# Causal multi-head attention layer followed by a top-2 mixture of experts

A Trainium2 kernel in raw Bass, and a series of changes to it. Each change is traced through the code, then its result is given.

The attention phase runs 8 sequences, each as four groups of four heads with eight slots per group, and every engine walks the same slots with its own instruction stream. For group s, `pass1` on TensorE puts scores into the `S1` banks of PSUM and VectorE takes row maxima into `mx`. Two groups later `pass2` recomputes the transposed scores with the maximum subtracted through row `MROW` of `qst`, ScalarE's `exps` writes `probs`, and `pv` multiplies by V. Counting semaphores such as `p1_done`, `red_done`, `p2_done`, `exp_done` and `pv_done` order the engines, and VectorE orders its own dependent steps with `chain`. The projections, layer norms and routing are pieces placed in the same slots, and an expert phase follows.

## The inputs

The reference program's inputs, by name, type and shape:

~~~text
L0_attn_x: float32 [8, 512, 256]
L0_attn_Wq: float32 [256, 256]
L0_attn_bq: float32 [256]
L0_attn_Wk: float32 [256, 256]
L0_attn_bk: float32 [256]
L0_attn_Wv: float32 [256, 256]
L0_attn_bv: float32 [256]
L0_attn_Wo: float32 [256, 256]
L0_attn_bo: float32 [256]
L0_ffn_router_w: float32 [256, 8]
L0_ffn_router_b: float32 [8]
L0_ffn_w_c_fc: float32 [8, 256, 1024]
L0_ffn_b_c_fc: float32 [8, 1, 1024]
L0_ffn_w_gate: float32 [8, 256, 1024]
L0_ffn_b_gate: float32 [8, 1, 1024]
L0_ffn_w_c_proj: float32 [8, 1024, 256]
L0_ffn_b_c_proj: float32 [8, 1, 256]
~~~

## The kernel

This version passes the check below. Parts that the changes do not touch are left out, as marked.

~~~python
import concourse.bass as bass
from concourse import mybir
from contextlib import ExitStack
import numpy as np
F32 = mybir.dt.float32
F32R = mybir.dt.float32r
BF16 = mybir.dt.bfloat16
I32 = mybir.dt.int32
ALU = mybir.AluOpType
ACT = mybir.ActivationFunctionType
AXX = mybir.AxisListType.X
P = 128
BATCH, T, C = 8, 512, 256
TT = T // P
CK = C // P
HEADS, DH = 16, 16
GH = 4
NG = HEADS // GH
NP = 4
ZROW = NP * DH
MROW = ZROW + 1
ROWS = MROW + 1
SLOTS = 8
FILLS = 12
E, K, HID = 8, 2, 1024
CAP = int(1.2 * K * T // E)
EROWS = BATCH * CAP
NSLOT = E * EROWS
HK = HID // P
EPS = 1e-5
MASKED = -1e30
RSQRT_MAGIC = float(0x5F3759DF)
THETA = 10000.0
FIRST_LOAD_AT = ((7, 3, 2), (8, 0, 6))
FIRST_SPLIT_AT = ((8, 0, 1), (8, 0, 3), (8, 1, 3))
LATE_FROM = (2, 2)
COS, SIN = 0, T
IDENT = 2 * T
CAUSAL = IDENT + P
LATER = CAUSAL + P
TRI = LATER + P
RANK = TRI + P
NCONST = RANK + E
def wait(eng, sem, n):
    if isinstance(n, int) and n <= 0:
        return
    eng.wait_ge(sem, n)
def wait_apart(eng, sem, n, passed):
    wait(eng, sem, n)
    if not isinstance(n, int):
        eng.sem_inc(passed, 1)
def there(b, first, last):
    return not isinstance(b, int) or first <= b <= last
def product3(nc, out, pairs):
# ... lines 55 to 59 left out
    def __init__(self, nc, place):
        self.nc, (self.at, self.end) = nc, place
    def skip(self, size):
        self.at += size
    def take(self, name, shape, dt=F32):
        offset = self.at
        self.at += int(np.prod(shape[1:])) * (2 if dt == BF16 else 4)
        assert self.at <= self.end
        return self.nc.alloc_sbuf_tensor_at(name, shape, dt, offset=offset, align_bytes=4)[:]
def set_apart(nc, ctx, name, size):
    place = nc.sbuf_base, nc.sbuf_base + size
    ctx.enter_context(nc.sbuf_tensor(name, [P, size // 4], F32))
    assert nc.sbuf_base == place[1]
    return place
def attention_phase(nc, d, rt, block, outer):
    ctx = ExitStack()
    with ctx:
        def sb(name, shape, dt=F32):
            return ctx.enter_context(nc.sbuf_tensor(name, shape, dt))
        def sem(name):
            rt[name] = outer.enter_context(nc.semaphore(name))
            return rt[name]
        early, late, kept = (Region(nc, rt[name]) for name in ("early", "late", "kept"))
        rope_table = early.take("rope_table", [P, 2 * T])
        cos, sin = rope_table[:, COS:COS + T], rope_table[:, SIN:SIN + T]
        consts = kept.take("consts_sb", [P, NCONST - 2 * T])
        ident = consts[:, IDENT - 2 * T:IDENT - 2 * T + P]
        rank = consts[:, RANK - 2 * T:RANK - 2 * T + E]
        rt["ident"] = ident
        ident_bf = sb("ident_bf", [P, P], BF16)
        causal_bf = sb("causal_bf", [P, P], BF16)
        later_bf = sb("later_bf", [P, P], BF16)
        tri_bf = kept.take("tri_bf", [P, P], BF16)
        ones_bf = kept.take("ones_bf", [P, P], BF16)
        zeros = early.take("zeros", [P, NSLOT * C // P // FILLS])
        wq = [early.take(f"wq_{part}", [P, CK, C], F32R) for part in ("hi", "lo")]
        wk = [early.take(f"wk_{part}", [P, CK, C], F32R) for part in ("hi", "lo")]
        wv = [early.take(f"wv_{part}", [P, CK, C], F32R) for part in ("hi", "lo")]
        wr = kept.take("wr", [P, CK, 32])
        bqk = sb("bqk", [P, 4])
        bv_all = sb("bv_all", [P, C])
# ... lines 101 to 158 left out
        st_zero, st_tok = sem("st_zero"), sem("st_tok")
        made, z_ready = sem("made"), sem("z_ready")
        ld_ones, wr_set = sem("ld_ones"), sem("wr_set")
        p1_done, p2_done, pv_done = sem("p1_done"), sem("p2_done"), sem("pv_done")
        maxT_done, atT_done = sem("maxT_done"), sem("atT_done")
        xT_done, qk_done, v_done = sem("xT_done"), sem("qk_done"), sem("v_done")
        oT_done, o_done, hT_done = sem("oT_done"), sem("o_done"), sem("hT_done")
        lt_done, lg_done, pf_done = sem("lt_done"), sem("lg_done"), sem("pf_done")
        exp_done, negmax_out, pv_out = sem("exp_done"), sem("negmax_out"), sem("pv_out")
        xl_out, w_split = sem("xl_out"), sem("w_split")
        xT_out, qk_out, oT_out, hT_out = sem("xT_out"), sem("qk_out"), sem("oT_out"), sem("hT_out")
        lt_out, ex_done = sem("lt_out"), sem("ex_done")
        red_done, at_out, v_out, v_moved = sem("red_done"), sem("at_out"), sem("v_out"), sem("v_moved")
        o_out, lg_out, pf_out = sem("o_out"), sem("lg_out"), sem("pf_out")
        mv1_done, mv2_done, xn_done, h_done = sem("mv1_done"), sem("mv2_done"), sem("xn_done"), sem("h_done")
        sin_done, rope_done, oh_done, dlt_done, put_done = (sem("sin_done"), sem("rope_done"), sem("oh_done"),
                                                            sem("dlt_done"), sem("put_done"))
        rs1_done, rs2_done = sem("rs1_done"), sem("rs2_done")
        cos_done, hilo_done, xr_done = sem("cos_done"), sem("hilo_done"), sem("xr_done")
# ... lines 178 to 180 left out
        PIECES = {
# ... lines 182 to 189 left out
        Q_AT = ((1, 1), (1, 4), (1, 6), (2, 1))
        FIRST = [at for at in sorted(PIECES) if PIECES[at][0] in "XQV"]
# ... lines 192 to 202 left out
        def freed(b, g, kind, n):
            return {
                "M": (negmax_out, 4 * b + g),
                "A": (at_out, 4 * b + g - 2),
                "X": (xl_out, 2 * b + 2 + n + 1),
                "Q": (qk_out, 4 * b + 4 + n + 1),
                "V": (v_out, 2 * b + 2 + n + 1),
                "T": (oT_out, 2 * b - 2 + n + 1),
                "O": (o_out, 2 * b - 2 + n + 1),
                "H": (hT_out, 2 * (b - 2) + n + 1),
                "L": (lt_out, b - 2 + 1),
                "R": (lg_out, b - 2 + 1),
                "F": (pf_out, b - 2 + 1),
            }[kind]
# ... lines 217 to 222 left out
                k = at - back
                bb = b if k >= 0 else b - 1
                gg, uu = keys[k % len(keys)]
                kind, n = PIECES[gg, uu]
                if (not isinstance(bb, int) or bb >= -1) and piece_there(bb, gg, kind):
                    if isinstance(bb, int) and bb == -1 and kind not in "XQV":
                        continue
                    return freed(bb, gg, kind, n)
            return None
        def before_late(b):
            return [(g, u) for g in range(NG) for u in range(SLOTS)
                    if not (isinstance(b, int) and b == BATCH) or (g, u) < LATE_FROM]
        @block.sync
        def _(sp):
            def load_x(b):
                wait(sp, xn_done, b)
                sp.dma_start(x_in[:], d["x"][bass.ts(b, T), :].rearrange("(t p) c -> p t c", p=P)).then_inc(ld_x, 16)
            def store_hilo(b, n):
                wait(sp, hilo_done, 4 * b + n + 1)
                dst = rt["qk"][b, n % 2, :, bass.ts(n // 2, P), :]
                sp.dma_start(dst.rearrange("h p t -> p h t"), hilo[:, n].bitcast(F32)).then_inc(st_hilo[n // 2], 16)
            def load_stack(b, g):
                wait_apart(sp, st_hilo[g // 2], 32 * (b + 1), sp_passed)
                wait_apart(sp, p2_done, 16 * (4 * b + g - 3), sp_passed)
                group = bass.ts(g, GH * DH)
                for i in range(2):
                    q = rt["qk"][b, 0, :, group, :].rearrange("c (d h) t -> d c (h t)", h=GH)
                    k = rt["qk"][b, 1, i, group, :].rearrange("(d c h) t -> d c (h t)", h=GH, c=1)\
                        .to_broadcast([DH, 2, GH * T])
                    for stack, src in ((qst, q), (kst, k)):
                        rows = stack[2 * DH * i:2 * DH * (i + 1), g].rearrange("r h t -> r (h t)").bitcast(F32)
                        sp.dma_start(rows, src).then_inc(ld_stack[g], 16)
            def send_max(b, g):
                s = 4 * b + g
                wait(sp, negmax_out, s)
                wait(sp, p2_done, 16 * (s - 4))
                sp.dma_start(qst[MROW:MROW + 1, (g - 1) % 4].bitcast(F32), negmax[:, (g - 1) % 2, :].bitcast(F32))\
                    .then_inc(ld_max, 16)
            def body_slot(b, g, u):
                if isinstance(b, int) and (b, g, u) in FIRST_LOAD_AT:
                    rt["load_first_weights"](sp, FIRST_LOAD_AT.index((b, g, u)))
                if u == 0 and g == 0 and there(b, 1, 6):
                    load_x(b + 1)
                if u == 0 and g < 3 and there(b, 1, 7):
                    load_stack(b, g + 1)
                if u == 0 and g == 3 and there(b, 0, 6):
                    load_stack(b + 1, 0)
                if u == 1 and piece_there(b, g, "M"):
                    send_max(b, g)
                if (g, u) == (1, 4) and there(b, 1, 8):
                    wait(sp, o_out, 2 * (b - 1))
                    sp.dma_start(xr[:], d["x"][bass.ts(b - 1, T), :].rearrange("(t p) c -> p t c", p=P))\
                        .then_inc(ld_xr, 16)
                if (g, u) in ((1, 7), (2, 2), (2, 4), (3, 1)) and there(b, 0, 6):
                    store_hilo(b + 1, ((1, 7), (2, 2), (2, 4), (3, 1)).index((g, u)))
                if (g, u) == (3, 4) and there(b, 1, 8):
                    wait(sp, o_out, 2 * b)
                    sp.dma_start(rt["x1"][bass.ts(b - 1, T), :].rearrange("(t p) c -> p t c", p=P), x1[:])\
                        .then_inc(st_x1, 16)
            def body(b):
                for g, u in before_late(b):
                    body_slot(b, g, u)
            load_x(0)
            sp.dma_start(consts[:], d["consts"][:, 2 * T:]).then_inc(ld_const, 16)
            sp.dma_start(rope_table, d["consts"][:, 0:2 * T]).then_inc(ld_w, 16)
            for w_sb, name in ((raw_q, "wqT"), (raw_k, "wkT"), (raw_v, "wvT"), (wo, "woT")):
                sp.dma_start(w_sb[:], d[name].rearrange("(k p) n -> p k n", p=P)).then_inc(ld_w, 16)
# ... lines 290 to 304 left out
        def _(pe):
            mm = nc.tensor.matmul
            def pass1(b, g, u):
                s = 4 * b + g
                i, pr = u // 2, u % 2
                if u == 0:
                    wait(pe, ld_stack[g], 64 * (b + 1))
                wait(pe, red_done, 8 * s + u - 1)
                width = max(2 * P, P * (i + 1))
                for hh in range(2):
                    h, bank = 2 * pr + hh, ps[:, S1 + 2 * (u % 2) + hh, :]
                    mm(bank[:, 0:width], qst[0:MROW, g, h, bass.ts(i, P)], kst[0:MROW, g, h, 0:width],
                       start=True, stop=False)
                    last = mm(bank[:, bass.ts(i, P)], ident_bf[:], causal_bf[:], start=False, stop=True)
                last.then_inc(p1_done, 1)
            def pass2(t, g, u):
                j, pr = u // 2, u % 2
                if u == 0:
                    wait(pe, ld_max, 16 * (t + 1))
                q0 = min(P * j, T - 2 * P)
                for hh in range(2):
                    h, n = 2 * pr + hh, 2 * u + hh
                    wait(pe, exp_done, 16 * t + n - 1)
                    mm(ps[:, S2 + hh, 0:T - q0], kst[0:ROWS, g, h, bass.ts(j, P)], qst[0:ROWS, g, h, q0:T],
                       start=True, stop=False)
                    mm(ps[:, S2 + hh, P * j - q0:P * (j + 1) - q0], ident_bf[:], later_bf[:], start=False, stop=True)\
                        .then_inc(p2_done, 1)
            def pv(t, bt, g, j):
                wait(pe, exp_done, 16 * t + 4 * j + 4)
                if j == 0:
                    wait(pe, pv_out, t)
                    if g == 0:
                        wait(pe, v_moved, bt + 1)
                for h in range(GH):
                    last = mm(pvb[32 * h:32 * h + 32, P * j:T], v_sb[:, j, GH * g + h, :], probs[:, j % 2, h, P * j:T],
                              start=(j == 0), stop=(j == TT - 1))
                last.then_inc(pv_done, 1)
            def turn(dst, src_of, n):
                for k in range(n):
                    last = nc.tensor.transpose(dst[:, bass.ts(k, P)], src_of(k), ident)
                return last
            def piece(b, g, u):
# ... lines 347 to 353 left out
                if kind == "M":
                    wait(pe, red_done, 8 * s)
                    for i in range(TT):
                        last = nc.tensor.transpose(misc[0:GH, bass.ts(i, P)], mx[:, (g - 1) % 2, i, :], ident)
                    last.then_inc(maxT_done, 1)
                elif kind == "A":
                    wait(pe, pv_out, s - 2)
                    turn(misc, lambda k: pv_sb[:, bass.ts(k, P)], TT).then_inc(atT_done, 1)
                elif kind == "X":
                    wait(pe, xn_done, b + 2)
                    turn(misc, lambda k: xn[:, k, bass.ts(n, P)], TT).then_inc(xT_done, 1)
                elif kind == "Q":
                    wait(pe, xl_out, 2 * (b + 2))
                    product3(nc, misc, [([w[:, c, bass.ts(n // 2, P)] for w in (wq, wk)[n % 2]], [x[:, c, :] for x in xnT])
                                   for c in range(CK)]).then_inc(qk_done, 1)
                elif kind == "V":
                    for k in range(2):
                        last = product3(nc, misc[:, bass.ts(k, C)],
                                       [([x[:, c, bass.ts(2 * n + k, P)] for x in xnT], [w[:, c, :] for w in wv])
                                        for c in range(CK)])
                    last.then_inc(v_done, 1)
                elif kind == "T":
                    wait(pe, at_out, 4 * b)
                    turn(misc, lambda k: attn[:, k, bass.ts(n, P)], TT).then_inc(oT_done, 1)
                elif kind == "O":
                    wait(pe, oT_out, 2 * b)
                    for k in range(2):
                        for c in range(CK):
                            last = mm(misc[:, bass.ts(k, C)], attnT[:, c, bass.ts(2 * n + k, P)], wo[:, c, :],
                                      start=(c == 0), stop=(c == CK - 1))
                    last.then_inc(o_done, 1)
                elif kind == "H":
                    wait(pe, h_done, b - 1)
                    turn(misc, lambda k: hn[:, k, bass.ts(n, P)], TT).then_inc(hT_done, 1)
                elif kind == "L":
                    wait(pe, hT_out, 2 * (b - 1))
                    for c in range(CK):
                        for k in range(TT):
                            last = mm(misc[32 * k:32 * k + 32, 0:P], wr[:, c, :], hT[:, c, bass.ts(k, P)],
                                      start=(c == 0), stop=(c == CK - 1))
                    last.then_inc(lt_done, 1)
                elif kind == "R":
                    wait(pe, lt_out, b - 1)
                    turn(misc, lambda k: lgT[:], 1).then_inc(lg_done, 1)
                elif kind == "F":
# ... lines 399 to 407 left out
                    for j in range(TT):
                        last = mm(out[:, :, 1, :], ones_bf[:],
                                  onehot_bf[:, j, 0:1, :].to_broadcast([P, TT, E]), start=False, stop=(j == TT - 1))
                    last.then_inc(pf_done, 1)
            def body(b):
                for g in range(4):
                    s = 4 * b + g
                    for u in range(SLOTS):
                        if (g, u) not in before_late(b):
                            continue
                        if there(b, 0, 7):
                            pass1(b, g, u)
                        if not isinstance(b, int) or 0 <= s - 2 <= 31:
                            pass2(s - 2, (g - 2) % 4, u)
                        if u in (3, 5, 7) and (not isinstance(b, int) or 0 <= s - 2 <= 31):
                            pv(s - 2, b - (g < 2), (g - 2) % 4, (u - 3) // 2)
                        if u == 1 and (not isinstance(b, int) or 0 <= s - 3 <= 31):
                            pv(s - 3, b - (g < 3), (g - 3) % 4, 3)
                        if (g, u) in PIECES:
                            piece(b, g, u)
            pe.wait_ge(ld_const, 16)
            pe.wait_ge(ld_w, 16 * 13)
            for g, u in FIRST:
                if PIECES[g, u] == ("Q", 0):
                    pe.wait_ge(w_split, 3)
                piece(-1, g, u)
            pe.wait_ge(made, 5)
            pe.wait_ge(ld_ones, 32)
            body(0)
            body(1)
            with pe.Fori(2, 7) as b:
                body(b)
            body(7)
            body(8)
            rt["late_slot"]["pe"] = piece
        @block.scalar
        def _(act):
            A = nc.scalar.activation
            def exps(t, u):
                j, pr = u // 2, u % 2
                q0 = min(P * j, T - 2 * P)
                for hh in range(2):
                    wait(act, p2_done, 16 * t + 2 * u + hh + 1)
                    if pr == 0 and hh == 0:
                        wait(act, pv_done, 4 * t + j - 1)
                    A(probs[:, j % 2, 2 * pr + hh, P * j:T], ps[:, S2 + hh, P * j - q0:T - q0], ACT.Exp,
                      scale=float(DH) ** -0.5).then_inc(exp_done, 1)
            def max_out(b, g):
                s = 4 * b + g
                wait(act, maxT_done, s)
                wait(act, p2_done, 16 * (s - 3) + 1)
                A(negmax[:, (g - 1) % 2, :], misc[0:GH, :], ACT.Copy, scale=-1.0).then_inc(negmax_out, 1)
            def body_slot(b, g, u):
                s = 4 * b + g
                if u == 1 and piece_there(b, g, "M"):
                    max_out(b, g)
                if u == 2 and (not isinstance(b, int) or 0 <= s - 3 <= 31):
                    wait(act, pv_done, 4 * (s - 2))
                    wait(act, atT_done, s - 3)
                    A(pv_sb[:], pvb, ACT.Copy).then_inc(pv_out, 1)
# ... lines 468 to 492 left out
                if (g, u) == (1, 4) and there(b, 2, 9):
                    wait(act, dlt_done, b - 1)
                    A(ex[:], dlt[:], ACT.Exp).then_inc(ex_done, 1)
                if not isinstance(b, int) or 0 <= s - 2 <= 31:
                    exps(s - 2, u)
            def body(b):
                for g, u in before_late(b):
                    body_slot(b, g, u)
            for n in range(CK):
                act.dma_start(bqk[:, n:n + 1], d["bq"][bass.ts(n, P)].rearrange("(p a) -> p a", a=1)).then_inc(ld_w, 16)
                act.dma_start(bqk[:, 2 + n:3 + n], d["bk"][bass.ts(n, P)].rearrange("(p a) -> p a", a=1))\
                    .then_inc(ld_w, 16)
# ... lines 505 to 521 left out
        def _(dve):
            V = nc.vector
            count = [0]
            def settle(steps_per_body, b, k, ins):
                ins.then_inc(dve_step, 1)
                dve.wait_ge(dve_step, (count[0] + k) if isinstance(b, int) else (count[0] + (b - 2) * steps_per_body + k))
            class Chain:
                def __init__(self, b):
                    self.b, self.k = b, 0
                def __call__(self, ins):
                    self.k += 1
                    settle(DVE_STEPS, self.b, self.k, ins)
            def layer_stats(chain, src, stats, mv, done):
                for k in range(TT):
                    ins = V.bn_stats(stats[:, k, :], src[:, k, :])
                chain(ins)
                if not isinstance(chain.b, int):
                    dve.sem_inc(dve_passed, 1)
                for k in range(TT):
                    ins = V.bn_aggr(mv[:, k, :], stats[:, k, :])
                ins.then_inc(done, 1)
            def normalise(dst, src, mv, rs, done):
                for k in range(TT):
                    ins = V.tensor_scalar(dst[:, k, :], src[:, k, :], mv[:, k, 0:1], rs[:, 1, k:k + 1],
                                          ALU.subtract, ALU.mult)
                ins.then_inc(done, 1)
            def choose(chain, b, k, src):
                chain(V.reduce_max(top[:, k, :], src, AXX))
# ... lines 550 to 554 left out
            def route(chain, b, part):
                if part == 0:
                    wait(dve, lg_done, b - 1)
                    V.tensor_tensor(logits[:], misc[:, 0:P].rearrange("p (t r) -> p t r", t=TT)[:, :, 0:E],
                                    rb_all[:].unsqueeze(1).to_broadcast([P, TT, E]), ALU.add).then_inc(lg_out, 1)
                    return
                if part == 1:
# ... lines 562 to 591 left out
            def body_slot(chain, b, g, u):
# ... lines 593 to 609 left out
                if (g, u) in ((2, 5), (3, 0)) and there(b, -1, 6):
# ... lines 611 to 613 left out
                    V.tensor_tensor(v_next[:, 2 * n:2 * n + 2, :], bank_of(b, 2, 4 + 3 * n).rearrange("p (k c) -> p k c", k=2),
                                    bv_all[:].unsqueeze(1).to_broadcast([P, 2, C]), ALU.add).then_inc(v_out, 1)
                if (g, u) in ((3, 2), (3, 3)) and piece_there(b, g, "O"):
                    n = u - 2
# ... lines 618 to 620 left out
                    V.tensor_tensor(x1[:, 2 * n:2 * n + 2, :], misc.rearrange("p (k c) -> p k c", k=2),
                                    xr[:, 2 * n:2 * n + 2, :], ALU.add).then_inc(o_out, 1)
                if (g, u) == (1, 6) and there(b, 2, 9):
                    slots(chain, b, 0)
                if (g, u) in ((0, 6), (1, 1), (1, 2)) and there(b, 2, 9):
                    route(chain, b, ((0, 6), (1, 1), (1, 2)).index((g, u)))
                if there(b, 0, 7):
                    wait(dve, p1_done, 8 * s + u + 1)
                    if u == 0:
                        wait(dve, maxT_done, s - 1)
                    i, pr = u // 2, u % 2
                    V.reduce_max(mx[:, g % 2, i, 2 * pr:2 * pr + 2],
                                 ps[:, S1 + 2 * (u % 2):S1 + 2 * (u % 2) + 2, 0:P * (i + 1)], AXX)\
                        .then_inc(red_done, 1)
                if (g, u) == (0, 0) and there(b, -1, 6):
                    wait(dve, ld_x, 16 * (b + 2))
                    layer_stats(chain, x_in, stats1, mv1, mv1_done)
                if (g, u) == (0, 5) and there(b, -1, 6):
                    wait(dve, rs1_done, b + 2)
                    wait(dve, xT_done, 2 * (b + 1))
                    normalise(xn, x_in, mv1, rs1, xn_done)
                if (g, u) == (2, 6) and there(b, 2, 9):
                    probabilities(chain, b)
# ... lines 644 to 657 left out
                if (g, u) == (2, 2) and there(b, 0, 7):
                    wait(dve, v_out, 2 * (b + 1))
                    wait(dve, pv_done, 16 * b)
                    V.tensor_copy(v_sb[:, :, :, 0:DH],
                                  v_next[:].rearrange("p t (h r) -> p t h r", h=HEADS)).then_inc(v_moved, 1)
# ... lines 663 to 670 left out
            def body(b):
                chain = Chain(b)
                for g, u in before_late(b):
                    body_slot(chain, b, g, u)
                    if isinstance(b, int) and (b, g, u) in FIRST_SPLIT_AT:
                        rt["split_first_hi"](dve, FIRST_SPLIT_AT.index((b, g, u)))
                return chain if not there(b, -1, 7) else chain.k
            DVE_STEPS = 4 + 1 + 1 + 11 + 4 + 6 + 4
            chain = Chain(0)
            V.memset(wr[:], 0.0).then_inc(wr_set, 1)
            body_slot(chain, -1, 0, 0)
            chain(V.memset(v_sb[:], 1.0))
            V.memset(ones_bf[:], 1.0).then_inc(made, 1)
            chain(V.memset(base[:], float(E * EROWS)))
            dve.wait_ge(ld_const, 16)
            body_slot(chain, -1, 0, 5)
            dve.wait_ge(ld_w, 16 * 13)
            V.tensor_copy(ident_bf[:], ident).then_inc(made, 1)
            V.tensor_copy(causal_bf[:], consts[:, CAUSAL - 2 * T:CAUSAL - 2 * T + P]).then_inc(made, 1)
            V.tensor_copy(later_bf[:], consts[:, LATER - 2 * T:LATER - 2 * T + P]).then_inc(made, 1)
            V.tensor_copy(tri_bf[:], consts[:, TRI - 2 * T:TRI - 2 * T + P]).then_inc(made, 1)
            for raw_w, w in ((raw_q, wq), (raw_k, wk), (raw_v, wv)):
                chain(V.tensor_copy(w[0], raw_w))
                V.tensor_tensor(w[1], raw_w, w[0].bitcast(F32), ALU.subtract).then_inc(w_split, 1)
            for g, u in ((0, 7), (1, 0), (1, 3), (1, 4), (1, 6), (1, 7), (2, 0), (2, 1), (2, 5), (2, 7), (3, 0)):
                body_slot(chain, -1, g, u)
            count[0] += chain.k
            count[0] += body(0)
            count[0] += body(1)
# ... lines 700 to 707 left out
        def _(pool):
            G = nc.gpsimd
            def rsqrt(before, mv, rs, done, newton_step):
                k = [0]
                def step(ins):
                    k[0] += 1
                    ins.then_inc(newton_step, 1)
                    wait_apart(pool, newton_step, NEWTON * before + k[0], pool_passed)
                v, y, a = rs[:, 0, :], rs[:, 1, :], rs[:, 2, :]
# ... lines 717 to 725 left out
            SCATTER_AT = ((2, 1), (2, 3), (2, 4), (2, 6))
            NEWTON = 13
            def body_slot(b, g, u):
                s = 4 * b + g
                if (g, u) == (0, 1) and there(b, -1, 6):
                    wait(pool, mv1_done, b + 2)
                    wait_apart(pool, xn_done, b + 1, pool_passed)
                    rsqrt(b + 1, mv1, rs1, rs1_done, newton1)
                if (g, u) == (3, 4) and there(b, 1, 8):
                    wait(pool, mv2_done, b)
                    wait_apart(pool, h_done, b - 1, pool_passed)
                    rsqrt(b - 1, mv2, rs2, rs2_done, newton2)
                if (g, u - 1) in Q_AT and there(b, -1, 6):
                    n = Q_AT.index((g, u - 1))
                    wait(pool, qk_out, 4 * b + 4 + n + 1)
                    wait(pool, rope_done, 4 * b + 4 + n - 1)
                    G.tensor_tensor(rope_c[:, n % 2, :], qk_b[:, n % 2, :], cos, ALU.mult).then_inc(cos_done, 1)
                if (g, u) in ((1, 5), (2, 0), (2, 2), (2, 7)) and there(b, -1, 6):
                    n = ((1, 5), (2, 0), (2, 2), (2, 7)).index((g, u))
                    wait(pool, rope_done, 4 * b + 4 + n + 1)
                    wait_apart(pool, st_hilo[n // 2], 32 * (b + 1), pool_passed)
                    G.tensor_scalar(hilo[:, n, 0, :], rope_s[:, n % 2, :], 1.0, 0.0, ALU.mult, ALU.add)\
                        .then_inc(hilo_half, 1)
                    pool.wait_ge(hilo_half, 4 * b + 4 + n + 1)
                    G.tensor_tensor(hilo[:, n, 1, :], rope_s[:, n % 2, :], hilo[:, n, 0, :].bitcast(F32),
                                    ALU.subtract).then_inc(hilo_done, 1)
                if (g, u) == (2, 1) and there(b, 1, 8):
                    wait(pool, ld_xr, 16 * b)
                    G.tensor_tensor(xr[:], xr[:], bo_all[:].unsqueeze(1).to_broadcast([P, TT, C]), ALU.add)\
                        .then_inc(xr_done, 1)
                if (g, u) in SCATTER_AT and there(b, 2, 9):
                    for n in range(2):
                        scatter(b, 2 * SCATTER_AT.index((g, u)) + n)
            def scatter(b, n):
                if n == 0:
                    wait_apart(pool, put_done, b - 1, pool_passed)
                G.indirect_dma_start(out=rt["tok"], out_offset=bass.IndirectOffsetOnAxis(ap=put_at[:, n:n + 1], axis=0),
                                     in_=hn[:, n // K, :], in_offset=None, bounds_check=NSLOT - 1, oob_is_err=False)\
                    .then_inc(st_tok, 16)
            def fill(n):
                flat = rt["tok"].rearrange("n c -> (n c)").rearrange("(p x) -> p x", p=P)
                pool.wait_ge(z_ready, 1)
                pool.dma_start(flat[:, bass.ts(n, zeros.shape[1])], zeros[:]).then_inc(st_zero, 16)
            def body(b):
                for n, (g, u) in enumerate(before_late(b)):
                    body_slot(b, g, u)
                    if isinstance(b, int) and b < 2 and n % 5 == 3 and n < 30:
                        fill(6 * b + n // 5)
                    if isinstance(b, int) and (b, g, u) in FIRST_SPLIT_AT:
                        rt["split_first_lo"](pool, FIRST_SPLIT_AT.index((b, g, u)))
            pool.dma_start(kst[ZROW:ROWS].rearrange("r g h t -> r (g h t)"),
                          d["rows"][1:2].bitcast(F32R).to_broadcast([2, NG * GH * T])).then_inc(ld_ones, 16)
            pool.dma_start(qst[ZROW:MROW].rearrange("r g h t -> r (g h t)"), d["rows"][0:1].bitcast(F32R))\
                .then_inc(ld_ones, 16)
# ... lines 780 to 790 left out
def channel_order(a):
    return a.reshape(*a.shape[:-1], NG, GH, DH).swapaxes(-1, -2).reshape(a.shape)
# ... lines 793 to 807 left out
def first_weights(nc, d, rt, outer):
    def sem(name):
        rt[name] = outer.enter_context(nc.semaphore(name))
        return rt[name]
# ... lines 812 to 841 left out
LATE_SLOTS = {
# ... lines 843 to 851 left out
def expert_phase(nc, d, rt, block):
    FULL = 3 * P
    BLK = ((0, FULL), (FULL, FULL), (2 * FULL, EROWS - 2 * FULL))
    WMAX = BLK[2][1]
    RING = 12
    NT = tuple(-(-w // P) for _, w in BLK)
    TB = (0, NT[0], NT[0] + NT[1])
    NTE = sum(NT)
    OB = 5
    WP = 2 * HID // 8
    ctx = ExitStack()
    with ctx:
        def sb(name, shape, dt=F32):
            return ctx.enter_context(nc.sbuf_tensor(name, shape, dt))
        def sem(name):
            return ctx.enter_context(nc.semaphore(name))
# ... lines 868 to 884 left out
        FC, GATE, TURN, PROJ = 0, 2, 4, 6
# ... lines 886 to 894 left out
        LAST = E - 1
        NB = TT * K
# ... lines 897 to 933 left out
        def _(sp):
# ... lines 935 to 942 left out
            def load_bias(e, epar):
                sp.dma_start(b_proj[:, epar, :], d["bp"][e].to_broadcast([P, C])).then_inc(ld_bp[epar], 16)
            def store(e, n):
                for k, size in tiles(n):
# ... lines 947 to 949 left out
            def body(half, par):
                e = 2 * half + par
                for n in range(3):
                    e2, n2 = step_of(e, n + 1)
                    last_rows = isinstance(e, int) and (e, n) == (0, 1)
                    if real(e2) and not last_rows:
                        if not (isinstance(e, int) and 3 * e + n < 1):
                            sp.wait_ge(turned, 2 * (3 * e + n))
                        load_rows(e2, n2, side(par, n + 1))
                    if real(e + 1):
                        sp.wait_ge(w_ready, 3 * e + n + 2)
                        rt["load_weights"](sp, e + 1, n, 1 - par)
                    e0, n0 = step_of(e, n - 1)
                    if real(e0):
                        store(e0, n0)
                    late_slots("sp", e, 8 * n + HK - 1)
                    if last_rows:
                        sp.wait_ge(turned, 2)
                        sp.wait_ge(rt["st_tok"], 16 * NB * BATCH)
                        load_rows(e2, n2, side(par, n + 1))
                    if n == 0 and real(e + 1):
                        load_bias(e + 1, 1 - par)
            sp.wait_ge(rt["pv_done"], 4 * NG * BATCH)
            sp.wait_ge(rt["h_done"], BATCH - 1)
            load_rows(0, 0, 0)
# ... lines 975 to 985 left out
        def _(pe):
            mm = nc.tensor.matmul
            def turn(e, half, epar, n, c):
# ... lines 989 to 995 left out
                for k, size in tiles(n):
                    last = nc.tensor.transpose(ps[:, TURN + c, P * k:P * k + size], rows[0:size, par, k, bass.ts(c, P)],
                                               ident[0:size, 0:size])
                last.then_inc(turned, 1)
            def up(e, n, par, hc):
                width, sd = BLK[n][1], side(par, n)
# ... lines 1002 to 1029 left out
            def body(half, par):
                e = 2 * half + par
                for n in range(3):
                    for hc in range(HK):
                        up(e, n, par, hc)
                        e0, n0 = step_of(e, n - 1)
                        if hc == 2 and real(e0):
                            project(e0, n0, par if n else 1 - par)
                        e2, n2 = step_of(e, n + 1)
                        half2, par2 = (half, par) if n < 2 else (half + par, 1 - par)
                        for c in turns(e, n, hc, 2, 5):
                            turn(e2, half2, par2, n2, c)
                        late_slots("pe", e, 8 * n + hc)
# ... lines 1043 to 1049 left out
        def split_in(eng, e, n, par, c, high):
# ... lines 1051 to 1053 left out
            if high:
                eng.wait_ge(turned, k + 1)
                nc.scalar.activation(xh[:, par, c, 0:width], src, ACT.Copy).then_inc(xh_done, 1)
            else:
                eng.wait_ge(xh_done, k + 1)
# ... lines 1059 to 1061 left out
        def _(act):
            A = nc.scalar.activation
            def silu(e, n, hc):
# ... lines 1065 to 1070 left out
                if not (isinstance(e, int) and u < 2):
                    act.wait_ge(al_done, u - 1)
                A(hid[:, hc % 2, 0:width], gated[:, hc % 2, 0:width], ACT.Silu).then_inc(hid_done, 1)
            def body(half, par):
                e = 2 * half + par
                for n in range(3):
                    width = BLK[n][1]
                    for hc in range(HK):
                        u = 8 * (3 * e + n) + hc
                        wait_apart(act, fc_done, u + 1, act_passed)
                        if not (isinstance(e, int) and u < 2):
                            wait_apart(act, gated_done, u - 1, act_passed)
                        A(fc[:, hc % 2, 0:width], ps[:, FC + hc % 2, 0:width], ACT.Identity,
                          bias=b_fc[:, e, hc:hc + 1]).then_inc(fc_out, 1)
                        silu(e, n, hc - 1)
                        e2, n2 = step_of(e, n + 1)
                        for c in turns(e, n, hc, 3, 6):
                            split_in(act, e2, n2, side(par, n + 1), c, True)
                        late_slots("act", e, 8 * n + hc)
# ... lines 1090 to 1110 left out
        def _(dve):
            V = nc.vector
            def hid_hi(e, n, hc):
# ... lines 1114 to 1121 left out
                dve.wait_ge(hid_done, u + 1)
                V.tensor_copy(ah[:, (8 * n + hc) % RING, 0:width], hid[:, hc % 2, 0:width]).then_inc(ah_done, 1)
            def hid_lo(n, hc):
                u = 8 * (3 * LAST + n) + hc
# ... lines 1126 to 1131 left out
            def combine(b):
                dve.wait_ge(gathered[b % len(got)], 16 * NB * (b // len(got) + 1))
                dve.wait_ge(ld_y[b % 4], 16 * (b // 4 + 1))
                for k, done in ((0, first_sum), (1, summed)):
                    for t in range(TT):
                        col = b * NB + K * t + k
                        ins = V.scalar_tensor_tensor(y[b % 4][:, t, :], got[b % len(got)][:, K * t + k, :],
                                                     rt["prob"][:, col:col + 1], y[b % 4][:, t, :], ALU.mult, ALU.add)
                    ins.then_inc(done, 1)
                    if k == 0:
                        dve.wait_ge(first_sum, b + 1)
            def tiles_out(e, half, n, par):
                if n == 0:
                    dve.wait_ge(ld_bp[par], 16 * half + 16)
                for k, size in tiles(n):
# ... lines 1147 to 1150 left out
                    V.tensor_tensor(o_sb[0:size, q % OB, :], ps[0:size, PROJ + q % 2, 0:C], b_proj[0:size, par, :],
                                    ALU.add).then_inc(tile_out, 1)
            def body(half, par):
                e = 2 * half + par
                for n in range(3):
                    width = BLK[n][1]
                    for hc in range(HK):
                        u = 8 * (3 * e + n) + hc
                        dve.wait_ge(gate_done, u + 1)
                        dve.wait_ge(fc_out, u + 1)
                        if not (isinstance(e, int) and u < 2):
                            dve.wait_ge(hid_done, u - 1)
                        V.scalar_tensor_tensor(gated[:, hc % 2, 0:width], ps[:, GATE + hc % 2, 0:width],
                                               b_gate[:, e, hc:hc + 1], fc[:, hc % 2, 0:width],
                                               ALU.add, ALU.mult).then_inc(gated_done, 1)
                        hid_hi(e, n, hc - 1)
                        if isinstance(e, int) and e == LAST and 8 * n + hc > 8:
                            hid_lo(n, hc - 1)
                        e0, n0 = step_of(e, n - 1)
                        if hc == 2 and real(e0):
                            tiles_out(e0, half if n else half - (1 - par), n0, par if n else 1 - par)
                        e2, n2 = step_of(e, n + 1)
                        for c in turns(e, n, hc, 4, 7):
                            split_in(dve, e2, n2, side(par, n + 1), c, False)
                        late_slots("dve", e, 8 * n + hc)
# ... lines 1176 to 1186 left out
        def _(pool):
            G = nc.gpsimd
# ... lines 1189 to 1197 left out
            def body(half, par):
                e = 2 * half + par
                for n in range(3 if real(e + 1) else 1):
                    for hc in range(HK):
# ... lines 1202 to 1204 left out
                        if ahead:
                            if isinstance(e, int) and e == 0:
                                if (n, hc) == (0, 0):
                                    pool.wait_ge(rt["pv_done"], 4 * NG * BATCH)
                                if (n, hc) == (1, 0):
                                    pool.wait_ge(rt["o_out"], 2 * BATCH)
# ... lines 1211 to 1226 left out
                        if ahead:
# ... lines 1228 to 1230 left out
                            if hc == HK - 1:
                                ins.then_inc(w_ready, 1)
                        late_slots("pool", e, 8 * n + hc)
            def stored(q):
                pool.wait_ge(st_o[q % OB], 16 * (NTE // OB * LAST + q // OB + 1))
            def gather(b):
# ... lines 1237 to 1240 left out
                for n in range(NB):
                    G.indirect_dma_start(
                        out=got[buf][:, n, :], out_offset=None, in_=rt["o"][0:there_now],
                        in_offset=bass.IndirectOffsetOnAxis(ap=rt["slot"][:, b * NB + n:b * NB + n + 1], axis=0),
                        bounds_check=there_now - 1, oob_is_err=False).then_inc(gathered[buf], 16)
            late_slots("pool", 0, -1)
            experts(pool, body)
# ... lines 1248 to 1261 left out
def build(nc, d):
    ctx = ExitStack()
    with ctx:
        def dram(name, shape):
            return nc.dram_tensor(name, shape, F32, kind="Internal").ap()
        rt = {
# ... lines 1268 to 1271 left out
            "slot": ctx.enter_context(nc.sbuf_tensor("slot_all", [P, BATCH * TT * K], I32)),
            "prob": ctx.enter_context(nc.sbuf_tensor("prob_all", [P, BATCH * TT * K], F32)),
# ... lines 1274 to 1276 left out
            "ps": ctx.enter_context(nc.psum_tensor("ps", [P, 8, T], F32)),
# ... lines 1278 to 1283 left out
def kernel(**inputs):
# ... lines 1285 to 1288 left out
    def attn(name):
        return _np.asarray(inputs["L0_attn_" + name])
    def ffn(name):
        return _np.asarray(inputs["L0_ffn_" + name])
# ... lines 1293 to 1307 left out
    d = {k[3:]: nc.dram_tensor(k, v.shape, _mybir.dt.from_np(v.dtype), kind="ExternalInput").ap()
         for k, v in arrays.items()}
    d["out"] = nc.dram_tensor("out_rows", [BATCH * T, C], F32, kind="ExternalOutput").ap()
# ... lines 1311 to 1314 left out
~~~

## The check

Each version is built for the chip and then run in the instruction-level simulator with its race detector on. The run must end, and the outputs must be finite and agree with the reference within bounds. A version can fail by a data race (a PSUM bank conflict among them), a semaphore race, a deadlock, NaN or inf, wrong values, a read of memory that it has not written, or a refusal by the build. The simulator fills memory that was never written with NaN and refuses most reads of bytes that still belong to an earlier tile.

## Change 1, to the kernel above

~~~diff
--- before.py
+++ after.py
@@ -86,9 +86,8 @@
         ident = consts[:, IDENT - 2 * T:IDENT - 2 * T + P]
         rank = consts[:, RANK - 2 * T:RANK - 2 * T + E]
         rt["ident"] = ident
-        ident_bf = sb("ident_bf", [P, P], BF16)
-        causal_bf = sb("causal_bf", [P, P], BF16)
-        later_bf = sb("later_bf", [P, P], BF16)
+        causal_row = sb("causal_row", [P, T])
+        masked = sb("masked", [P, 2, T], BF16)
         tri_bf = kept.take("tri_bf", [P, P], BF16)
         ones_bf = kept.take("ones_bf", [P, P], BF16)
         zeros = early.take("zeros", [P, NSLOT * C // P // FILLS])
@@ -165,6 +164,7 @@
         oT_done, o_done, hT_done = sem("oT_done"), sem("o_done"), sem("hT_done")
         lt_done, lg_done, pf_done = sem("lt_done"), sem("lg_done"), sem("pf_done")
         exp_done, negmax_out, pv_out = sem("exp_done"), sem("negmax_out"), sem("pv_out")
+        cut_done = sem("cut_done")
         xl_out, w_split = sem("xl_out"), sem("w_split")
         xT_out, qk_out, oT_out, hT_out = sem("xT_out"), sem("qk_out"), sem("oT_out"), sem("hT_out")
         lt_out, ex_done = sem("lt_out"), sem("ex_done")
@@ -313,9 +313,8 @@
                 width = max(2 * P, P * (i + 1))
                 for hh in range(2):
                     h, bank = 2 * pr + hh, ps[:, S1 + 2 * (u % 2) + hh, :]
-                    mm(bank[:, 0:width], qst[0:MROW, g, h, bass.ts(i, P)], kst[0:MROW, g, h, 0:width],
-                       start=True, stop=False)
-                    last = mm(bank[:, bass.ts(i, P)], ident_bf[:], causal_bf[:], start=False, stop=True)
+                    last = mm(bank[:, 0:width], qst[0:MROW, g, h, bass.ts(i, P)], kst[0:MROW, g, h, 0:width],
+                              start=True, stop=True)
                 last.then_inc(p1_done, 1)
             def pass2(t, g, u):
                 j, pr = u // 2, u % 2
@@ -326,11 +325,9 @@
                     h, n = 2 * pr + hh, 2 * u + hh
                     wait(pe, exp_done, 16 * t + n - 1)
                     mm(ps[:, S2 + hh, 0:T - q0], kst[0:ROWS, g, h, bass.ts(j, P)], qst[0:ROWS, g, h, q0:T],
-                       start=True, stop=False)
-                    mm(ps[:, S2 + hh, P * j - q0:P * (j + 1) - q0], ident_bf[:], later_bf[:], start=False, stop=True)\
-                        .then_inc(p2_done, 1)
+                       start=True, stop=True).then_inc(p2_done, 1)
             def pv(t, bt, g, j):
-                wait(pe, exp_done, 16 * t + 4 * j + 4)
+                wait(pe, cut_done, 4 * t + j + 1)
                 if j == 0:
                     wait(pe, pv_out, t)
                     if g == 0:
@@ -431,7 +428,7 @@
                 if PIECES[g, u] == ("Q", 0):
                     pe.wait_ge(w_split, 3)
                 piece(-1, g, u)
-            pe.wait_ge(made, 5)
+            pe.wait_ge(made, 3)
             pe.wait_ge(ld_ones, 32)
             body(0)
             body(1)
@@ -629,9 +626,12 @@
                     if u == 0:
                         wait(dve, maxT_done, s - 1)
                     i, pr = u // 2, u % 2
-                    V.reduce_max(mx[:, g % 2, i, 2 * pr:2 * pr + 2],
-                                 ps[:, S1 + 2 * (u % 2):S1 + 2 * (u % 2) + 2, 0:P * (i + 1)], AXX)\
-                        .then_inc(red_done, 1)
+                    width = P * (i + 1)
+                    for hh in range(2):
+                        ins = V.tensor_tensor_reduce(masked[:, hh, 0:width], ps[:, S1 + 2 * (u % 2) + hh, 0:width],
+                                                     causal_row[:, T - width:T], 1.0, -3e38, ALU.add, ALU.max,
+                                                     mx[:, g % 2, i, 2 * pr + hh:2 * pr + hh + 1])
+                    ins.then_inc(red_done, 1)
                 if (g, u) == (0, 0) and there(b, -1, 6):
                     wait(dve, ld_x, 16 * (b + 2))
                     layer_stats(chain, x_in, stats1, mv1, mv1_done)
@@ -685,9 +685,8 @@
             dve.wait_ge(ld_const, 16)
             body_slot(chain, -1, 0, 5)
             dve.wait_ge(ld_w, 16 * 13)
-            V.tensor_copy(ident_bf[:], ident).then_inc(made, 1)
-            V.tensor_copy(causal_bf[:], consts[:, CAUSAL - 2 * T:CAUSAL - 2 * T + P]).then_inc(made, 1)
-            V.tensor_copy(later_bf[:], consts[:, LATER - 2 * T:LATER - 2 * T + P]).then_inc(made, 1)
+            V.memset(causal_row[:, 0:T - P], 0.0)
+            V.tensor_copy(causal_row[:, T - P:T], consts[:, CAUSAL - 2 * T:CAUSAL - 2 * T + P]).then_inc(made, 1)
             V.tensor_copy(tri_bf[:], consts[:, TRI - 2 * T:TRI - 2 * T + P]).then_inc(made, 1)
             for raw_w, w in ((raw_q, wq), (raw_k, wk), (raw_v, wv)):
                 chain(V.tensor_copy(w[0], raw_w))
@@ -756,6 +755,13 @@
                 if (g, u) in SCATTER_AT and there(b, 2, 9):
                     for n in range(2):
                         scatter(b, 2 * SCATTER_AT.index((g, u)) + n)
+                if u % 2 == 1 and (not isinstance(b, int) or 0 <= s - 2 <= 31):
+                    cut(s - 2, u // 2)
+            def cut(t, j):
+                wait(pool, exp_done, 16 * t + 4 * j + 4)
+                G.affine_select(probs[:, j % 2, :, bass.ts(j, P)], probs[:, j % 2, :, bass.ts(j, P)],
+                                [[0, GH], [1, P]], ALU.is_ge, 0.0, base=0, channel_multiplier=-1)\
+                    .then_inc(cut_done, 1)
             def scatter(b, n):
                 if n == 0:
                     wait_apart(pool, put_done, b - 1, pool_passed)
~~~

The causal mask leaves TensorE: VectorE adds `causal_row` to the scores while taking the row maxima, and GpSimd's `cut` zeroes the masked entries of `probs` after the exponentials. Two things are to be checked: whether `cut_done` orders every `pv` read of `probs` behind its `cut` with no cycle of waits through GpSimd's slots, and whether `mx` bounds every score that `cut` keeps.

`cut(t, j)` waits for `exp_done` at `16 * t + 4 * j + 4` and raises `cut_done` once, in order of t and j, so `pv`'s count `4 * t + j + 1` names its own block. Those exponentials need `pv_done` at `4 * t + j - 1`, which is `pv(t, j - 2)` and so `cut(t, j - 2)`, four slots earlier on GpSimd. These waits run only backwards.

`mx` takes its maximum after `causal_row` is added over all `P * (i + 1)` keys, so it bounds every kept score. It does not bound the masked scores that `exps` now exponentiates, a second fault, but `exps` starts only at s = 2.

`masked` is indexed by `hh` alone, so every slot rewrites the first 128 columns of both halves. At s = 0, slot 0 is settled by the `chain` in `layer_stats`. Slot 2 waits for `p1_done` 3, and its `pass1` waited for `red_done` 1, which is slot 0. Nothing printed orders slot 1's write of `masked[:, 0, 0:width]` before slot 2's: a data race. No printed line reads `masked`, so a chip would lose no value.

Verdict: it fails with a data race.

Result: the version failed with a data race.

~~~text
RaceCondition: Single-core race (core 0)
WRITE(masked) without proper synchronization with prior op WRITE(masked) which is DVE instruction #54, but this WRITE is only synchronized with DVE instructions through #49.
Prior Instruction I-3771 : DVE TENSOR_TENSOR_REDUCE_ADD_MAX wait:S[p1_done]>=2 out=[dt.bfloat16@masked_set:[[1024, 128], [1, 128]], dt.float32@mx_set+2:[[32, 128], [1, 1]]] in=[dt.float32@ps_set+1024:[[4096, 128], [1, 128]], dt.float32@causal_row_set+384:[[512, 128], [1, 128]], -300000000000000000000000000000000000000, 1] isa_opcode=174 verify=True op_name=TENSOR_TENSOR_REDUCE_ADD_MAX rd1_en=True subdim=0 shape=CustomDveShape.TTSS imm2=0.0 row=1 perf_max=0 stateful=False 
[cut]
~~~

## Change 2, to the kernel above

~~~diff
--- before.py
+++ after.py
@@ -86,9 +86,8 @@
         ident = consts[:, IDENT - 2 * T:IDENT - 2 * T + P]
         rank = consts[:, RANK - 2 * T:RANK - 2 * T + E]
         rt["ident"] = ident
-        ident_bf = sb("ident_bf", [P, P], BF16)
-        causal_bf = sb("causal_bf", [P, P], BF16)
-        later_bf = sb("later_bf", [P, P], BF16)
+        causal_row = sb("causal_row", [P, T])
+        masked = sb("masked", [P, 2, T], BF16)
         tri_bf = kept.take("tri_bf", [P, P], BF16)
         ones_bf = kept.take("ones_bf", [P, P], BF16)
         zeros = early.take("zeros", [P, NSLOT * C // P // FILLS])
@@ -165,6 +164,7 @@
         oT_done, o_done, hT_done = sem("oT_done"), sem("o_done"), sem("hT_done")
         lt_done, lg_done, pf_done = sem("lt_done"), sem("lg_done"), sem("pf_done")
         exp_done, negmax_out, pv_out = sem("exp_done"), sem("negmax_out"), sem("pv_out")
+        cut_done = sem("cut_done")
         xl_out, w_split = sem("xl_out"), sem("w_split")
         xT_out, qk_out, oT_out, hT_out = sem("xT_out"), sem("qk_out"), sem("oT_out"), sem("hT_out")
         lt_out, ex_done = sem("lt_out"), sem("ex_done")
@@ -229,6 +229,13 @@
                         continue
                     return freed(bb, gg, kind, n)
             return None
+        PAIRED, TILES2 = 4, 12
+        def tiles2(t, u, hh):
+            return TILES2 * t + (2 * u + hh + 1 if u < PAIRED else PAIRED + u + 1)
+        def scores1(u, width):
+            if width > 2 * P:
+                return [ps[:, S1 + 2 * (u % 2) + hh, 0:width] for hh in range(2)]
+            return [ps[:, S1 + 2 * (u % 2), width * hh:width * (hh + 1)] for hh in range(2)]
         def before_late(b):
             return [(g, u) for g in range(NG) for u in range(SLOTS)
                     if not (isinstance(b, int) and b == BATCH) or (g, u) < LATE_FROM]
@@ -243,7 +250,7 @@
                 sp.dma_start(dst.rearrange("h p t -> p h t"), hilo[:, n].bitcast(F32)).then_inc(st_hilo[n // 2], 16)
             def load_stack(b, g):
                 wait_apart(sp, st_hilo[g // 2], 32 * (b + 1), sp_passed)
-                wait_apart(sp, p2_done, 16 * (4 * b + g - 3), sp_passed)
+                wait_apart(sp, p2_done, TILES2 * (4 * b + g - 3), sp_passed)
                 group = bass.ts(g, GH * DH)
                 for i in range(2):
                     q = rt["qk"][b, 0, :, group, :].rearrange("c (d h) t -> d c (h t)", h=GH)
@@ -313,9 +320,8 @@
                 width = max(2 * P, P * (i + 1))
                 for hh in range(2):
                     h, bank = 2 * pr + hh, ps[:, S1 + 2 * (u % 2) + hh, :]
-                    mm(bank[:, 0:width], qst[0:MROW, g, h, bass.ts(i, P)], kst[0:MROW, g, h, 0:width],
-                       start=True, stop=False)
-                    last = mm(bank[:, bass.ts(i, P)], ident_bf[:], causal_bf[:], start=False, stop=True)
+                    last = mm(bank[:, 0:width], qst[0:MROW, g, h, bass.ts(i, P)], kst[0:MROW, g, h, 0:width],
+                              start=True, stop=True)
                 last.then_inc(p1_done, 1)
             def pass2(t, g, u):
                 j, pr = u // 2, u % 2
@@ -326,11 +332,9 @@
                     h, n = 2 * pr + hh, 2 * u + hh
                     wait(pe, exp_done, 16 * t + n - 1)
                     mm(ps[:, S2 + hh, 0:T - q0], kst[0:ROWS, g, h, bass.ts(j, P)], qst[0:ROWS, g, h, q0:T],
-                       start=True, stop=False)
-                    mm(ps[:, S2 + hh, P * j - q0:P * (j + 1) - q0], ident_bf[:], later_bf[:], start=False, stop=True)\
-                        .then_inc(p2_done, 1)
+                       start=True, stop=True).then_inc(p2_done, 1)
             def pv(t, bt, g, j):
-                wait(pe, exp_done, 16 * t + 4 * j + 4)
+                wait(pe, cut_done, 4 * t + j + 1)
                 if j == 0:
                     wait(pe, pv_out, t)
                     if g == 0:
@@ -431,7 +435,7 @@
                 if PIECES[g, u] == ("Q", 0):
                     pe.wait_ge(w_split, 3)
                 piece(-1, g, u)
-            pe.wait_ge(made, 5)
+            pe.wait_ge(made, 3)
             pe.wait_ge(ld_ones, 32)
             body(0)
             body(1)
@@ -629,9 +633,12 @@
                     if u == 0:
                         wait(dve, maxT_done, s - 1)
                     i, pr = u // 2, u % 2
-                    V.reduce_max(mx[:, g % 2, i, 2 * pr:2 * pr + 2],
-                                 ps[:, S1 + 2 * (u % 2):S1 + 2 * (u % 2) + 2, 0:P * (i + 1)], AXX)\
-                        .then_inc(red_done, 1)
+                    width = P * (i + 1)
+                    for hh in range(2):
+                        ins = V.tensor_tensor_reduce(masked[:, hh, 0:width], ps[:, S1 + 2 * (u % 2) + hh, 0:width],
+                                                     causal_row[:, T - width:T], 1.0, -3e38, ALU.add, ALU.max,
+                                                     mx[:, g % 2, i, 2 * pr + hh:2 * pr + hh + 1])
+                    ins.then_inc(red_done, 1)
                 if (g, u) == (0, 0) and there(b, -1, 6):
                     wait(dve, ld_x, 16 * (b + 2))
                     layer_stats(chain, x_in, stats1, mv1, mv1_done)
@@ -685,9 +692,8 @@
             dve.wait_ge(ld_const, 16)
             body_slot(chain, -1, 0, 5)
             dve.wait_ge(ld_w, 16 * 13)
-            V.tensor_copy(ident_bf[:], ident).then_inc(made, 1)
-            V.tensor_copy(causal_bf[:], consts[:, CAUSAL - 2 * T:CAUSAL - 2 * T + P]).then_inc(made, 1)
-            V.tensor_copy(later_bf[:], consts[:, LATER - 2 * T:LATER - 2 * T + P]).then_inc(made, 1)
+            V.memset(causal_row[:, 0:T - P], 0.0)
+            V.tensor_copy(causal_row[:, T - P:T], consts[:, CAUSAL - 2 * T:CAUSAL - 2 * T + P]).then_inc(made, 1)
             V.tensor_copy(tri_bf[:], consts[:, TRI - 2 * T:TRI - 2 * T + P]).then_inc(made, 1)
             for raw_w, w in ((raw_q, wq), (raw_k, wk), (raw_v, wv)):
                 chain(V.tensor_copy(w[0], raw_w))
@@ -756,6 +762,13 @@
                 if (g, u) in SCATTER_AT and there(b, 2, 9):
                     for n in range(2):
                         scatter(b, 2 * SCATTER_AT.index((g, u)) + n)
+                if u % 2 == 1 and (not isinstance(b, int) or 0 <= s - 2 <= 31):
+                    cut(s - 2, u // 2)
+            def cut(t, j):
+                wait(pool, exp_done, 16 * t + 4 * j + 4)
+                G.affine_select(probs[:, j % 2, :, bass.ts(j, P)], probs[:, j % 2, :, bass.ts(j, P)],
+                                [[0, GH], [1, P]], ALU.is_ge, 0.0, base=0, channel_multiplier=-1)\
+                    .then_inc(cut_done, 1)
             def scatter(b, n):
                 if n == 0:
                     wait_apart(pool, put_done, b - 1, pool_passed)
~~~

Masking moves to a VectorE add into `masked` and a GpSimd `cut` on `probs`, and `load_stack` counts `p2_done` in units of `TILES2`. Two things are to be checked: whether `load_stack`'s threshold matches the increments that `pass2` makes per group before `qst` and `kst` are reloaded, and whether `pv` reads each `probs` block only after `cut` has zeroed its masked entries.

`pass2` raises `p2_done` once for each of 8 slots and 2 heads, 16 per group. `load_stack(1, 0)` waits for `TILES2 * 1`, 12, so it may overwrite group 0 of `qst` and `kst` while slots 6 and 7 of t = 0 still have to read them. This is a fault, but no `pass2` runs before s = 2.

`cut` raises `cut_done` once per block behind `exp_done` `16 * t + 4 * j + 4`, and `pv` waits for `4 * t + j + 1`. Each `pv` read follows its own `cut`.

The new output `masked` fails earlier, at s = 0. It has one half per `hh` and none per slot. VectorE's slot 1 and slot 2 both write its first 128 columns. Slot 2 waits for `p1_done` 3; that `pass1` waited for `red_done` 1, so only slot 0's step is known complete. The Trainium skill's VectorE page says that the flush between ops is no data-visibility fence, and no printed wait covers slot 1. The two writes race. Nothing printed reads `masked`, so this overlap alone would not harm a chip.

Verdict: it fails with a data race.

Result: the version failed with a data race.

~~~text
RaceCondition: Single-core race (core 0)
WRITE(masked) without proper synchronization with prior op WRITE(masked) which is DVE instruction #54, but this WRITE is only synchronized with DVE instructions through #49.
Prior Instruction I-3775 : DVE TENSOR_TENSOR_REDUCE_ADD_MAX wait:S[p1_done]>=2 out=[dt.bfloat16@masked_set:[[1024, 128], [1, 128]], dt.float32@mx_set+2:[[32, 128], [1, 1]]] in=[dt.float32@ps_set+1024:[[4096, 128], [1, 128]], dt.float32@causal_row_set+384:[[512, 128], [1, 128]], -300000000000000000000000000000000000000, 1] isa_opcode=174 verify=True op_name=TENSOR_TENSOR_REDUCE_ADD_MAX rd1_en=True subdim=0 shape=CustomDveShape.TTSS imm2=0.0 row=1 perf_max=0 stateful=False 
[cut]
~~~

## Change 3, to the kernel above

~~~diff
--- before.py
+++ after.py
@@ -431,7 +431,7 @@
                 if PIECES[g, u] == ("Q", 0):
                     pe.wait_ge(w_split, 3)
                 piece(-1, g, u)
-            pe.wait_ge(made, 5)
+            pe.wait_ge(made, 3)
             pe.wait_ge(ld_ones, 32)
             body(0)
             body(1)
~~~

TensorE's wait on `made` before `body(0)` is lowered from 5 to 3, while VectorE still makes five increments. Two things are to be checked: whether the first three increments of `made` cover the copies into `ident_bf` and `causal_bf` that `pass1` reads, and whether another wait on VectorE orders the copies into `later_bf` and `tri_bf` before TensorE first reads them.

VectorE raises `made` in this order: the memset of `ones_bf`, then the copies into `ident_bf`, `causal_bf`, `later_bf` and `tri_bf`. The Trainium skill's PSUM page states that VectorE's queue is strict FIFO and that an increment attached to an engine instruction fires on its completion. A count of 3 therefore means that `ones_bf`, `ident_bf` and `causal_bf` are written, which are the two operands of `pass1`'s mask matmul in slot 0 of `body(0)`, and one more.

`later_bf` is first read by `pass2(0, ...)` at s = 2. Before that, in TensorE's program order, `pass1(0, 0, 2)` waits for `red_done` 1. That increment belongs to a `reduce_max` in VectorE's `body(0)`, issued after all five of these writes and after the `chain` steps on the weights, each of which makes VectorE wait on `dve_step`. So both remaining copies are complete by then. The pieces in `FIRST` are only of kinds X, Q and V, and their printed code reads neither buffer. In addition, TensorE waits for `w_split` 3 at `("Q", 0)`, and those increments follow the copy into `tri_bf` on VectorE. Every read stays behind its write.

Verdict: it passes the check.

Result: the version passed the check.
